# A change to a kernel

A Trainium2 kernel in raw Bass for eight cores. Each change is traced through the code before it is run; then its result is given, and at the end why.

## The inputs

From the reference program:

~~~python
kernel_name = 'mk_rec_standalone_d1_rec_r8_72dab2'
~~~

The reference program's inputs, by name, type and shape, before any split over the cores:

~~~text
r_categorical_input: int32 [2048, 26]
L0_rec_numerical_input: float32 [2048, 13]
L0_rec_emb_tables: float32 [26, 12500, 32]
L0_rec_alphas: float32 [3, 845]
L0_rec_cross_bias: float32 [3, 845]
L0_rec_W1: float32 [845, 1024]
L0_rec_b1: float32 [1024]
L0_rec_W2: float32 [1024, 512]
L0_rec_b2: float32 [512]
L0_rec_W3: float32 [512, 256]
L0_rec_b3: float32 [256]
L0_rec_Wc: float32 [1101, 1]
L0_rec_bc: float32 [1]
~~~

## The kernel

This version passes the check below.

~~~python
import concourse.bass as bass
from concourse import mybir
from contextlib import ExitStack
CORES = 8
P = 128
def chunk_cuts(tables, emb_width):
    per = P // emb_width
    return [0, *range(per - 1, tables, per), tables]
def build(B, TABLES, VOCAB, EMB, NUMS, H1, H2, H3, CROSS):
    fp32, fp32r, i32 = mybir.dt.float32, mybir.dt.float32r, mybir.dt.int32
    ALU = mybir.AluOpType
    ACT = mybir.ActivationFunctionType
    AX = mybir.AxisListType
    TILES = B // P
    assert TILES == 2 and B == TILES * P
    M1, M3 = H1 // P, H3 // P
    BANK = 512
    HALVES = H1 // BANK
    assert HALVES == 2
    M_PER_HALF = M1 // HALVES
    cuts = chunk_cuts(TABLES, EMB)
    CHUNKS = len(cuts) - 1
    VECS = 2 * CROSS + 1
    DOTS = CROSS + 1
    W_COL = CROSS
    NUM_AT = cuts[1] * EMB
    ONE_AT = NUM_AT + NUMS
    assert ONE_AT < P
    B3_AT = CHUNKS * VECS
    WCH_AT = B3_AT + M3
    BC_AT = WCH_AT + M3
    SMALL = BC_AT + 1
    SMALL_AT = TILES * TABLES
    NUMS_AT = SMALL_AT + SMALL
    FIRST = NUMS_AT + TILES * NUMS
    BETA01, BETA02, BETA12, GAMMA0, GAMMA1, GAMMA2, B3WC = range(7)
    TOTAL, ONE_BETA01, ONE_BETA12 = range(7, 10)
    BIAS_DOTS = ((CROSS + 1, 1), (CROSS + 1, 2), (CROSS + 2, 2),
                 (CROSS + 1, W_COL), (CROSS + 2, W_COL), (CROSS + 3, W_COL))
    W1_CUTS = (0, 1, CHUNKS)
    W2_LOADS = 2
    M_PER_LOAD = M1 // W2_LOADS
    W2_PIECES = ((), (0,), (1, 2), (3, 4), (5, 6))
    W2_LAST = (7,)
    AHEAD, FREE_CHUNKS = 2, 5
    PARTS = ((0, H2 // 2), (H2 // 2, H2))
    def tables(k):
        return range(cuts[k], cuts[k + 1])
    def width(k):
        return ONE_AT + 1 if k == 0 else len(tables(k)) * EMB
    def column(t):
        k = max(k for k in range(CHUNKS) if cuts[k] <= t)
        return k * P + (t - cuts[k]) * EMB
    XW = (CHUNKS - 1) * P + width(CHUNKS - 1)
    DOTS_CUT = (CHUNKS - 2) * P
    nc = bass.Bass("TRN2", target_bir_lowering=False)
    def given(name, shape, dt=fp32):
        return nc.dram_tensor(name, shape, dt, kind="ExternalInput").ap()
    first = given("first", [P, FIRST])
    emb = given("emb", [TABLES, VOCAB, EMB])
    w1 = given("w1", [P, CHUNKS, H1])
    w2 = given("w2", [P, M1, H2])
    dot_vecs = given("dot_vecs", [P, DOTS, XW])
    w3T_b2 = given("w3T_b2", [P, M3 + 1, H2])
    out = nc.dram_tensor("out", [1, B], fp32, kind="ExternalOutput").ap()
    rows = emb.rearrange("t v e -> (t v) e")
    ctx = ExitStack()
    def sb(name, shape, dt=fp32):
        return ctx.enter_context(nc.sbuf_tensor(name, shape, dt))
    def pb(name):
        return ctx.enter_context(nc.psum_tensor(name, [P, BANK], fp32))
    def sem(name):
        return ctx.enter_context(nc.semaphore(name))
    with ctx:
        first_sb = sb("first_sb", [P, FIRST])
        cat_sb = first_sb[:, 0:SMALL_AT].bitcast(i32)
        small_sb = first_sb[:, SMALL_AT:NUMS_AT]
        nums_sb = first_sb[:, NUMS_AT:FIRST].rearrange("p (t n) -> p t n", n=NUMS)
        table_no = sb("table_no", [P, TILES, TABLES])
        clipped = sb("clipped", [P, TILES, TABLES])
        lifted = sb("lifted", [P, TILES, TABLES])
        idx = sb("idx", [P, TILES, TABLES], i32)
        x = sb("x", [P, TILES, CHUNKS * P])
        xT = sb("xT", [P, CHUNKS, B])
        h = sb("h", [P, TILES, H1])
        h0_turned = sb("h0_turned", [P, H1])
        h_hi = sb("h_hi", [P, H1], fp32r)
        h_lo = sb("h_lo", [P, H1], fp32r)
        w1_sb = sb("w1_sb", [P, CHUNKS, H1])
        w2_sb = sb("w2_sb", [P, M1, H2])
        w2_hi = sb("w2_hi", [P, M1, H2], fp32r)
        w2_lo = sb("w2_lo", [P, M1, H2], fp32r)
        dot_vecs_sb = sb("dot_vecs_sb", [P, DOTS, XW])
        prod = sb("prod", [P, DOTS, XW])
        w3T_sb = sb("w3T_sb", [P, M3 + 1, H2])
        b2_sb = w3T_sb[:, M3, :]
        vecs = small_sb[:, 0:B3_AT].rearrange("p (k v) -> p k v", v=VECS)
        ident = sb("ident", [P, P])
        ones = sb("ones", [P, P])
        warm = sb("warm", [P, 1])
        wch_rep = sb("wch_rep", [P, M3, P])
        head_bc = sb("head_bc", [P, H2])
        bias_prod = sb("bias_prod", [P, 7, CHUNKS])
        bias_part = sb("bias_part", [P, 7])
        cst = sb("cst", [P, 10])
        relu2 = sb("relu2", [P, TILES, H2])
        dots_sb = sb("dots_sb", [P, TILES, DOTS])
        rest_dots = sb("rest_dots", [P, DOTS])
        p1, p2, p3, cross, crossed = (sb(n, [P, TILES]) for n in ("p1", "p2", "p3", "cross", "crossed"))
        deep = sb("deep", [P, TILES + 1])
        prob = sb("prob", [1, B])
        acc1 = [[pb(f"acc1_{j}_{b}") for b in range(HALVES)] for j in range(TILES)]
        turned = pb("turned")
        hT = [pb(f"hT_{b}") for b in range(HALVES)]
        w2_hi_ps = hT
        acc2_0 = pb("acc2_0")
        acc2_a, acc2_b = acc1[0]
        sums = acc2_0[:, 0:7]
        head_ps = acc2_0
        row = turned[0:1, 0:B]
        first_in = sem("first_in")
        nums_set = sem("nums_set")
        dot_vecs_in = sem("dot_vecs_in")
        w1_in = [sem(f"w1_in{i}") for i in range(len(W1_CUTS) - 1)]
        w2_in = [sem(f"w2_in{i}") for i in range(W2_LOADS)]
        w3_in = sem("w3_in")
        tables_numbered = sem("tables_numbered")
        pads_set = sem("pads_set")
        ident_zero = sem("ident_zero")
        ident_set = sem("ident_set")
        ones_set = sem("ones_set")
        idx_step = sem("idx_step")
        idx_ready = sem("idx_ready")
        landed = [[sem(f"landed{j}_{k}") for k in range(CHUNKS)] for j in range(TILES)]
        wch_spread = sem("wch_spread")
        bias_step = sem("bias_step")
        bias_part_ready = sem("bias_part_ready")
        sums_done = sem("sums_done")
        cst_step = sem("cst_step")
        head_done = sem("head_done")
        head_ready = sem("head_ready")
        b2_set = sem("b2_set")
        transposed = sem("transposed")
        xT_ready = sem("xT_ready")
        l1_done = sem("l1_done")
        h_ready = [[sem(f"h_ready{j}_{b}") for b in range(HALVES)] for j in range(TILES)]
        hT_done = sem("hT_done")
        hT_copied = sem("hT_copied")
        hi_ready = sem("hi_ready")
        lo_ready = sem("lo_ready")
        w2_hi_ready = sem("w2_hi_ready")
        w2_hi_copied = sem("w2_hi_copied")
        w2_lo_ready = sem("w2_lo_ready")
        l2_done = sem("l2_done")
        deep_ready = sem("deep_ready")
        dots_ready = [sem(f"dots_ready{j}") for j in range(TILES)]
        dots_summed = sem("dots_summed")
        cross_step = sem("cross_step")
        crossed_ready = sem("crossed_ready")
        row_done = sem("row_done")
        prob_ready = sem("prob_ready")
        stored = sem("stored")
        block = ctx.enter_context(nc.Block())
        def half(b):
            return slice(b * BANK, (b + 1) * BANK)
        @block.sync
        def _(sp):
            sp.dma_start(first_sb[:, :], first).then_inc(first_in, 16)
            for i, (lo, hi) in enumerate(zip(W1_CUTS[:-1], W1_CUTS[1:])):
                sp.dma_start(w1_sb[:, lo:hi, :], w1[:, lo:hi, :]).then_inc(w1_in[i], 16)
                if i == 0:
                    sp.dma_start(w3T_sb[:, :, :], w3T_b2).then_inc(w3_in, 16)
            for i in range(W2_LOADS):
                part = slice(i * M_PER_LOAD, (i + 1) * M_PER_LOAD)
                sp.dma_start(w2_sb[:, part, :], w2[:, part, :]).then_inc(w2_in[i], 16)
            sp.dma_start(dot_vecs_sb[:, :, :], dot_vecs).then_inc(dot_vecs_in, 16)
            sp.dma_start(out, prob[:, :])._wait_ge(prob_ready, 1).then_inc(stored, 16)
            sp.wait_ge(stored, 16)
        @block.gpsimd
        def _(pool):
            pool.iota(table_no[:, :, :], pattern=[[0, TILES], [1, TABLES]], base=0, channel_multiplier=0,
                      allow_small_or_imprecise_dtypes=True).then_inc(tables_numbered, 1)
            pool.memset(ident[:, :], 0.0).then_inc(ident_zero, 1)
            pool.memset(x[:, :, ONE_AT:ONE_AT + 1], 1.0).then_inc(pads_set, 1)
            pool.memset(x[:, :, ONE_AT + 1:P], 0.0).then_inc(pads_set, 1)
            pool.affine_select(out=ident[:, :], in_=ident[:, :], compare_op=ALU.not_equal, fill=1.0,
                               base=0, pattern=[[-1, P]], channel_multiplier=1
                               )._wait_ge(ident_zero, 1).then_inc(ident_set, 1)
            for j in range(TILES):
                for k in range(CHUNKS):
                    if j * CHUNKS + k >= FREE_CHUNKS:
                        pool.wait_ge(transposed, j * CHUNKS + k - AHEAD + 1)
                    if j == 0 and k < 2:
                        pool.wait_ge(idx_ready, k + 1)
                    for t in tables(k):
                        pool.indirect_dma_start(
                            out=x[:, j, column(t):column(t) + EMB], out_offset=None, in_=rows,
                            in_offset=bass.IndirectOffsetOnAxis(ap=idx[:, j, t:t + 1], axis=0),
                        ).then_inc(landed[j][k], 16)
        @block.scalar
        def _(act):
            act.wait_ge(ones_set, 1)
            act.activation(warm[:, :], ones[:, 0:1], ACT.Sigmoid)
            act.wait_ge(first_in, 16)
            act.activation(x[:, :, NUM_AT:ONE_AT], nums_sb, ACT.Copy).then_inc(nums_set, 1)
            for c in range(M3):
                act.activation(wch_rep[:, c, :], ones[:, :], ACT.Copy,
                               scale=small_sb[:, WCH_AT + c:WCH_AT + c + 1]).then_inc(wch_spread, 1)
            act.activation(head_bc[:, :], head_ps[:, :], ACT.Copy)._wait_ge(head_done, 1).then_inc(head_ready, 1)
            act.activation(acc2_0[:, :], b2_sb[:, :], ACT.Copy)._wait_ge(head_ready, 1).then_inc(b2_set, 1)
            for m in range(M1):
                if m % M_PER_LOAD == 0:
                    act.wait_ge(w2_in[m // M_PER_LOAD], 16)
                act.activation(w2_hi[:, m, :], w2_sb[:, m, :], ACT.Copy).then_inc(w2_hi_ready, 1)
                if m >= len(w2_hi_ps):
                    act.wait_ge(w2_lo_ready, m - len(w2_hi_ps) + 1)
                act.activation(w2_hi_ps[m % len(w2_hi_ps)][:, :], w2_hi[:, m, :].bitcast(fp32),
                               ACT.Copy)._wait_ge(w2_hi_ready, m + 1).then_inc(w2_hi_copied, 1)
            def relu1(j, b):
                act.activation(h[:, j, half(b)], acc1[j][b][:, :], ACT.Relu
                               )._wait_ge(l1_done, j * HALVES + b + 1).then_inc(h_ready[j][b], 1)
            def high(b):
                act.activation(h_hi[:, half(b)], hT[b][:, :], ACT.Relu
                               )._wait_ge(hT_done, HALVES + b + 1).then_inc(hi_ready, 1)
            for b in range(HALVES):
                relu1(0, b)
            for b in range(HALVES):
                act.activation(h0_turned[:, half(b)], hT[b][:, :], ACT.Copy)._wait_ge(hT_done, b + 1).then_inc(hT_copied, 1)
            for acc, (lo, hi) in zip((acc2_a, acc2_b), PARTS):
                act.activation(acc[:, 0:hi - lo], b2_sb[:, lo:hi], ACT.Copy).then_inc(b2_set, 1)
            act.activation(h[:, 1, half(0)], acc1[1][0][:, :], ACT.Copy)._wait_ge(l1_done, HALVES + 1).then_inc(h_ready[1][0], 1)
            for b in range(HALVES):
                high(b)
            act.activation(prob[:, :], row, ACT.Sigmoid)._wait_ge(row_done, 1).then_inc(prob_ready, 1)
        @block.tensor
        def _(pe):
            pe.wait_ge(ones_set, 1)
            pe.matmul(sums, ones[:, :], bias_part[:, :], start=True, stop=True
                      )._wait_ge(bias_part_ready, 1).then_inc(sums_done, 1)
            def turn(j, k):
                if j == 0 and k == 0:
                    pe.wait_ge(nums_set, 1)
                    pe.wait_ge(pads_set, 2)
                n = width(k)
                pe.transpose(turned[0:n, 0:P], x[:, j, k * P:k * P + n], ident[:, :]
                             )._wait_ge(landed[j][k], 16 * len(tables(k))).then_inc(transposed, 1)
            def layer1(j, k):
                last = CHUNKS - 1 if j == 0 else CHUNKS - 2
                if j == 0 and k in W1_CUTS:
                    pe.wait_ge(w1_in[W1_CUTS.index(k)], 16)
                n = width(k)
                for b in range(HALVES):
                    mm = pe.matmul(acc1[j][b][:, :], xT[0:n, k, j * P:(j + 1) * P], w1_sb[0:n, k, half(b)],
                                   start=(k == 0), stop=(k == last))
                    if b == 0:
                        mm._wait_ge(xT_ready, j * CHUNKS + k + 1)
                    if k == last:
                        mm.then_inc(l1_done, 1)
            def turn_h(b):
                pe.wait_ge(w2_lo_ready, M1 - HALVES + b + 1)
                for i in range(M_PER_HALF):
                    m = b * M_PER_HALF + i
                    mm = pe.transpose(hT[b][:, i * P:(i + 1) * P], h[:, 0, m * P:(m + 1) * P], ident[:, :])
                    if i == 0:
                        mm._wait_ge(h_ready[0][b], 1)
                mm.then_inc(hT_done, 1)
            def turn_sums(b):
                for i in range(M_PER_HALF):
                    m = b * M_PER_HALF + i
                    mm = pe.matmul(hT[b][:, i * P:(i + 1) * P], h[:, 1, m * P:(m + 1) * P], ident[:, :], start=(i == 0),
                                   stop=False, skip_group_check=True)
                    if i == 0:
                        mm._wait_ge(h_ready[1][b], 1)
            def add_last_chunk(b):
                k = CHUNKS - 1
                n = width(k)
                for i in range(M_PER_HALF):
                    m = b * M_PER_HALF + i
                    mm = pe.matmul(hT[b][:, i * P:(i + 1) * P], w1_sb[0:n, k, m * P:(m + 1) * P], xT[0:n, k, P:B],
                                   start=False, stop=(i == M_PER_HALF - 1), skip_group_check=True)
                    if b == 0 and i == 0:
                        mm._wait_ge(xT_ready, TILES * CHUNKS)
                mm.then_inc(hT_done, 1)
            def layer2_0(ms):
                for m in ms:
                    mm = pe.matmul(acc2_0[:, :], h0_turned[:, m * P:(m + 1) * P], w2_sb[:, m, :], start=False,
                                   stop=(m == M1 - 1), skip_group_check=True)
                    if m % M_PER_HALF == 0:
                        mm._wait_ge(hT_copied, m // M_PER_HALF + 1)
                    if m == M1 - 1:
                        mm.then_inc(l2_done, 1)
            def layer2(ms, acc, lo, hi, first, last):
                which = ms[0] // M_PER_HALF + 1
                for m in ms:
                    for w in (w2_hi, w2_lo):
                        mm = pe.matmul(acc[:, 0:hi - lo], h_hi[:, m * P:(m + 1) * P], w[:, m, lo:hi], start=False,
                                       stop=False, skip_group_check=True)
                        if first and m == ms[0] and w is w2_hi:
                            mm._wait_ge(hi_ready, which)
                for m in ms:
                    mm = pe.matmul(acc[:, 0:hi - lo], h_lo[:, m * P:(m + 1) * P], w2_hi[:, m, lo:hi], start=False,
                                   stop=(last and m == ms[-1]), skip_group_check=True)
                    if first and m == ms[0]:
                        mm._wait_ge(lo_ready, which)
                if last:
                    mm.then_inc(l2_done, 1)
            def to_row(column, j, start, stop):
                return pe.matmul(row[:, j * P:(j + 1) * P], column, ident[:, :], start=start, stop=stop,
                                 skip_group_check=True)
            pe.wait_ge(cst_step, 1)
            pe.wait_ge(wch_spread, M3)
            for c in range(M3):
                mm = pe.matmul(head_ps[:, :], wch_rep[:, c, :], w3T_sb[:, c, :], start=(c == 0), stop=(c == M3 - 1))
                if c == 0:
                    mm._wait_ge(w3_in, 16)
            mm.then_inc(head_done, 1)
            pe.wait_ge(ident_set, 1)
            for k in range(CHUNKS):
                turn(0, k)
                layer1(0, k)
            for k in range(CHUNKS):
                if k == CHUNKS - 1:
                    layer2_0(W2_LAST)
                    for b in range(HALVES):
                        turn_sums(b)
                turn(1, k)
                if k < HALVES:
                    turn_h(k)
                if k == 1:
                    pe.wait_ge(b2_set, 1)
                if k < len(W2_PIECES):
                    layer2_0(W2_PIECES[k])
                if k < CHUNKS - 1:
                    layer1(1, k)
            for b in range(HALVES):
                add_last_chunk(b)
            to_row(crossed[:, 0:1], 0, True, False)._wait_ge(crossed_ready, 1)
            to_row(deep[:, 0:1], 0, False, True)._wait_ge(deep_ready, 1)
            both = [*zip((acc2_a, acc2_b), PARTS)]
            pe.wait_ge(b2_set, 1 + len(both))
            for acc, part in both:
                layer2([*range(M_PER_HALF)], acc, *part, part is PARTS[0], False)
            for acc, part in both:
                layer2([*range(M_PER_HALF, M1)], acc, *part, part is PARTS[0], True)
            to_row(crossed[:, 1:2], 1, False, False)._wait_ge(crossed_ready, TILES)
            for part in range(len(PARTS)):
                mm = to_row(deep[:, 1 + part:2 + part], 1, False, part == len(PARTS) - 1)
                mm._wait_ge(deep_ready, TILES + part)
            mm.then_inc(row_done, 1)
        @block.vector
        def _(dve):
            nc.vector.memset(ones[:, :], 1.0).then_inc(ones_set, 1)
            dve.wait_ge(first_in, 16)
            flat = [cat_sb, *(t[:, :, :].rearrange("p t c -> p (t c)") for t in (clipped, lifted, table_no, idx))]
            for i, part in enumerate((slice(0, cuts[1]), slice(cuts[1], TILES * TABLES))):
                given_no, clip, lift, number, at = (t[:, part] for t in flat)
                nc.vector.tensor_scalar(clip, given_no, float(VOCAB - 1), float(-VOCAB),
                                        ALU.min, ALU.max).then_inc(idx_step, 1)
                step = nc.vector.scalar_tensor_tensor(lift, given_no, 0.0, number, ALU.is_lt, ALU.add)
                if i == 0:
                    step._wait_ge(tables_numbered, 1)
                step.then_inc(idx_step, 1)
                nc.vector.scalar_tensor_tensor(at, lift, float(VOCAB), clip, ALU.mult, ALU.add
                                               )._wait_ge(idx_step, 2 * (i + 1)).then_inc(idx_ready, 1)
            nc.vector.memset(bias_prod[:, :, :], 0.0).then_inc(bias_step, 1)
            dve.wait_ge(bias_step, 1)
            for i, (u, v) in enumerate(BIAS_DOTS):
                nc.vector.tensor_tensor(bias_prod[:, i, :], vecs[:, :, u], vecs[:, :, v], ALU.mult).then_inc(bias_step, 1)
            nc.vector.tensor_tensor(bias_prod[:, B3WC, 0:M3], small_sb[:, B3_AT:B3_AT + M3],
                                    small_sb[:, WCH_AT:WCH_AT + M3], ALU.mult).then_inc(bias_step, 1)
            nc.vector.tensor_reduce(bias_part[:, :], bias_prod[:, :, :], AX.X, ALU.add
                                    )._wait_ge(bias_step, 1 + len(BIAS_DOTS) + 1).then_inc(bias_part_ready, 1)
            nc.vector.tensor_copy(cst[:, 0:7], sums)._wait_ge(sums_done, 1).then_inc(cst_step, 1)
            nc.vector.scalar_tensor_tensor(cst[:, TOTAL:TOTAL + 1], cst[:, GAMMA2:GAMMA2 + 1], cst[:, B3WC:B3WC + 1],
                                           small_sb[:, BC_AT:BC_AT + 1], ALU.add, ALU.add
                                           )._wait_ge(cst_step, 1).then_inc(cst_step, 1)
            for plus_one, of in ((ONE_BETA01, BETA01), (ONE_BETA12, BETA12)):
                nc.vector.tensor_scalar(cst[:, plus_one:plus_one + 1], cst[:, of:of + 1], 1.0, None,
                                        ALU.add).then_inc(cst_step, 1)
            def const(i):
                return cst[:, i:i + 1]
            def copy_turned(j, k):
                n = width(k)
                nc.vector.tensor_copy(xT[0:n, k, j * P:(j + 1) * P], turned[0:n, 0:P]
                                      )._wait_ge(transposed, j * CHUNKS + k + 1).then_inc(xT_ready, 1)
            def dots(j, first, last, into):
                if j == 0:
                    dve.wait_ge(dot_vecs_in, 16)
                for d in range(DOTS):
                    nc.vector.scalar_tensor_tensor(prod[:, d, first:last], x[:, j, first:last], 1.0,
                                                   dot_vecs_sb[:, d, first:last], ALU.mult, ALU.mult,
                                                   accum_out=into[:, d:d + 1]).then_inc(dots_ready[j], 1)
            def low(b):
                nc.vector.scalar_tensor_tensor(h_lo[:, half(b)], hT[b][:, :], 0.0, h_hi[:, half(b)].bitcast(fp32),
                                               ALU.max, ALU.subtract)._wait_ge(hi_ready, b + 1).then_inc(lo_ready, 1)
            def low2(m):
                nc.vector.tensor_tensor(w2_lo[:, m, :], w2_sb[:, m, :], w2_hi_ps[m % len(w2_hi_ps)][:, :],
                                        ALU.subtract)._wait_ge(w2_hi_copied, m + 1).then_inc(w2_lo_ready, 1)
            def deep_share(j, share, acc, lo, hi, done):
                dve.wait_ge(l2_done, done)
                nc.vector.scalar_tensor_tensor(relu2[:, j, lo:hi], acc[:, 0:hi - lo], 0.0,
                                               head_bc[:, lo:hi], ALU.max, ALU.mult,
                                               accum_out=share).then_inc(deep_ready, 1)
            def cross_layers(j):
                STEPS = 6
                dot = [dots_sb[:, j, d:d + 1] for d in range(DOTS)]
                q1, q2, q3, q = (a[:, j:j + 1] for a in (p1, p2, p3, cross))
                nc.vector.tensor_scalar(q1, dot[0], 1.0, None, ALU.add).then_inc(cross_step, 1)
                nc.vector.tensor_scalar(q2, dot[1], q1, const(ONE_BETA01), ALU.mult, ALU.add
                                        )._wait_ge(cross_step, j * STEPS + 1).then_inc(cross_step, 1)
                nc.vector.tensor_scalar(q3, dot[2], q1, const(BETA02), ALU.mult, ALU.add).then_inc(cross_step, 1)
                nc.vector.tensor_scalar(q, dot[3], q1, const(GAMMA0), ALU.mult, ALU.add).then_inc(cross_step, 1)
                nc.vector.tensor_scalar(q3, q3, q2, const(ONE_BETA12), ALU.mult, ALU.add
                                        )._wait_ge(cross_step, j * STEPS + 4).then_inc(cross_step, 1)
                nc.vector.tensor_scalar(q, q, q2, const(GAMMA1), ALU.mult, ALU.add).then_inc(cross_step, 1)
                nc.vector.tensor_scalar(crossed[:, j:j + 1], q, q3, const(TOTAL), ALU.mult, ALU.add
                                        )._wait_ge(cross_step, j * STEPS + 6).then_inc(crossed_ready, 1)
            low2_beside = [(), (), (), (0, 1), (2, 3, 4), (5, 6, 7), ()]
            assert [*sum(low2_beside, ())] == [*range(M1)] and len(low2_beside) == CHUNKS
            for k in range(CHUNKS):
                copy_turned(0, k)
                for m in low2_beside[k]:
                    low2(m)
            for k in range(CHUNKS):
                if k == CHUNKS - 1:
                    nc.vector.tensor_copy(h[:, 1, half(1)], acc1[1][1][:, :]
                                          )._wait_ge(l1_done, TILES * HALVES).then_inc(h_ready[1][1], 1)
                copy_turned(1, k)
                if k == 1:
                    dots(0, 0, XW, dots_sb[:, 0, :])
                elif k == 3:
                    dve.wait_ge(dots_ready[0], DOTS)
                    dve.wait_ge(cst_step, 4)
                    cross_layers(0)
                elif k == 4:
                    dots(1, 0, DOTS_CUT, dots_sb[:, 1, :])
            dve.wait_ge(head_ready, 1)
            deep_share(0, deep[:, 0:1], acc2_0, 0, H2, 1)
            for b in range(HALVES):
                low(b)
            dots(1, DOTS_CUT, XW, rest_dots)
            nc.vector.tensor_tensor(dots_sb[:, 1, :], dots_sb[:, 1, :], rest_dots[:, :], ALU.add
                                    )._wait_ge(dots_ready[1], 2 * DOTS).then_inc(dots_summed, 1)
            dve.wait_ge(dots_summed, 1)
            cross_layers(1)
            deep_share(1, deep[:, 1:2], acc2_a, *PARTS[0], 2)
            deep_share(1, deep[:, 2:3], acc2_b, *PARTS[1], 3)
    return nc
def kernel(r_categorical_input, L0_rec_numerical_input, L0_rec_emb_tables, L0_rec_alphas, L0_rec_cross_bias,
           L0_rec_W1, L0_rec_b1, L0_rec_W2, L0_rec_b2, L0_rec_W3, L0_rec_b3, L0_rec_Wc, L0_rec_bc):
    import numpy as np
    from concourse.bass_utils import run_bass_kernel_spmd
    cat, num, emb = (np.asarray(a) for a in (r_categorical_input, L0_rec_numerical_input, L0_rec_emb_tables))
    alphas, cross_bias = np.asarray(L0_rec_alphas), np.asarray(L0_rec_cross_bias)
    W1, b1, W2, b2 = (np.asarray(a) for a in (L0_rec_W1, L0_rec_b1, L0_rec_W2, L0_rec_b2))
    W3, b3, Wc, bc = (np.asarray(a) for a in (L0_rec_W3, L0_rec_b3, L0_rec_Wc, L0_rec_bc))
    rows = cat.shape[0] // CORES
    tiles = rows // P
    tables, vocab, emb_width = emb.shape
    D, H1 = W1.shape
    H2, H3 = W3.shape
    cuts = chunk_cuts(tables, emb_width)
    embs, nums = tables * emb_width, num.shape[1]
    chunk_rows = [[*range(lo * emb_width, hi * emb_width)] for lo, hi in zip(cuts[:-1], cuts[1:])]
    chunk_rows[0] += range(embs, D)
    def by_chunk(a):
        padded = np.zeros((P, len(cuts) - 1, a.shape[1]), np.float32)
        for k, at in enumerate(chunk_rows):
            padded[:len(at), k] = a[at]
        return padded
    w1 = by_chunk(W1)
    w1[len(chunk_rows[0]), 0] = b1
    vecs = by_chunk(np.concatenate([alphas, Wc[:D].T, cross_bias], axis=0).T)
    used = (len(cuts) - 2) * P + len(chunk_rows[-1])
    dot_vecs = vecs[:, :, :alphas.shape[0] + 1].transpose(2, 1, 0).reshape(alphas.shape[0] + 1, -1)[:, :used]
    small = np.concatenate([vecs.reshape(P, -1), b3.reshape(-1, P).T, Wc[D:].reshape(-1, P).T,
                            np.repeat(bc.reshape(1, 1), P, axis=0)], axis=1)
    shared = {
        "emb": np.ascontiguousarray(emb), "w1": w1,
        "w2": np.ascontiguousarray(W2.reshape(-1, P, H2).transpose(1, 0, 2)),
        "dot_vecs": np.ascontiguousarray(np.repeat(dot_vecs[None], P, axis=0)),
        "w3T_b2": np.concatenate([W3.T.reshape(-1, P, H2).transpose(1, 0, 2),
                                  np.repeat(b2.reshape(1, 1, H2), P, axis=0)], axis=1),
    }
    in_maps = []
    for c in range(CORES):
        mine = slice(c * rows, (c + 1) * rows)
        indices = cat[mine].reshape(tiles, P, tables).transpose(1, 0, 2).reshape(P, -1)
        numbers = num[mine].reshape(tiles, P, nums).transpose(1, 0, 2).reshape(P, -1)
        in_maps.append({**shared, "first": np.concatenate([np.ascontiguousarray(indices, np.int32).view(np.float32),
                                                           small, numbers], axis=1)})
    nc = build(rows, tables, vocab, emb_width, num.shape[1], H1, H2, H3, alphas.shape[0])
    res = run_bass_kernel_spmd(nc, in_maps, core_ids=list(range(CORES)))
    return np.concatenate([res.results[c]["out"].reshape(rows, 1) for c in range(CORES)], axis=0)
~~~

## The check

Each version is built for the chip and then run in the instruction-level simulator with its race detector on. The run must end, and the outputs must be finite and agree with the reference within bounds. A version can fail by a data race, a semaphore race, a deadlock, NaN or inf, wrong values, a read of memory that it has not written, or a refusal by the build. The simulator fills memory that was never written with NaN and refuses most reads of bytes that still belong to an earlier tile.

## Change 1, to the kernel above

~~~diff
--- before.py
+++ after.py
@@ -112,7 +112,6 @@
         acc1 = [[pb(f"acc1_{j}_{b}") for b in range(HALVES)] for j in range(TILES)]
         turned = pb("turned")
         hT = [pb(f"hT_{b}") for b in range(HALVES)]
-        w2_hi_ps = hT
         acc2_0 = pb("acc2_0")
         acc2_a, acc2_b = acc1[0]
         sums = acc2_0[:, 0:7]
@@ -149,7 +148,6 @@
         hi_ready = sem("hi_ready")
         lo_ready = sem("lo_ready")
         w2_hi_ready = sem("w2_hi_ready")
-        w2_hi_copied = sem("w2_hi_copied")
         w2_lo_ready = sem("w2_lo_ready")
         l2_done = sem("l2_done")
         deep_ready = sem("deep_ready")
@@ -161,6 +159,8 @@
         prob_ready = sem("prob_ready")
         stored = sem("stored")
         block = ctx.enter_context(nc.Block())
+        def w2_part(i):
+            return slice(i * M_PER_LOAD, (i + 1) * M_PER_LOAD)
         def half(b):
             return slice(b * BANK, (b + 1) * BANK)
         @block.sync
@@ -171,8 +171,7 @@
                 if i == 0:
                     sp.dma_start(w3T_sb[:, :, :], w3T_b2).then_inc(w3_in, 16)
             for i in range(W2_LOADS):
-                part = slice(i * M_PER_LOAD, (i + 1) * M_PER_LOAD)
-                sp.dma_start(w2_sb[:, part, :], w2[:, part, :]).then_inc(w2_in[i], 16)
+                sp.dma_start(w2_sb[:, w2_part(i), :], w2[:, w2_part(i), :]).then_inc(w2_in[i], 16)
             sp.dma_start(dot_vecs_sb[:, :, :], dot_vecs).then_inc(dot_vecs_in, 16)
             sp.dma_start(out, prob[:, :])._wait_ge(prob_ready, 1).then_inc(stored, 16)
             sp.wait_ge(stored, 16)
@@ -208,14 +207,9 @@
                                scale=small_sb[:, WCH_AT + c:WCH_AT + c + 1]).then_inc(wch_spread, 1)
             act.activation(head_bc[:, :], head_ps[:, :], ACT.Copy)._wait_ge(head_done, 1).then_inc(head_ready, 1)
             act.activation(acc2_0[:, :], b2_sb[:, :], ACT.Copy)._wait_ge(head_ready, 1).then_inc(b2_set, 1)
-            for m in range(M1):
-                if m % M_PER_LOAD == 0:
-                    act.wait_ge(w2_in[m // M_PER_LOAD], 16)
-                act.activation(w2_hi[:, m, :], w2_sb[:, m, :], ACT.Copy).then_inc(w2_hi_ready, 1)
-                if m >= len(w2_hi_ps):
-                    act.wait_ge(w2_lo_ready, m - len(w2_hi_ps) + 1)
-                act.activation(w2_hi_ps[m % len(w2_hi_ps)][:, :], w2_hi[:, m, :].bitcast(fp32),
-                               ACT.Copy)._wait_ge(w2_hi_ready, m + 1).then_inc(w2_hi_copied, 1)
+            for i in range(W2_LOADS):
+                act.activation(w2_hi[:, w2_part(i), :], w2_sb[:, w2_part(i), :], ACT.Copy
+                               )._wait_ge(w2_in[i], 16).then_inc(w2_hi_ready, 1)
             def relu1(j, b):
                 act.activation(h[:, j, half(b)], acc1[j][b][:, :], ACT.Relu
                                )._wait_ge(l1_done, j * HALVES + b + 1).then_inc(h_ready[j][b], 1)
@@ -257,7 +251,6 @@
                     if k == last:
                         mm.then_inc(l1_done, 1)
             def turn_h(b):
-                pe.wait_ge(w2_lo_ready, M1 - HALVES + b + 1)
                 for i in range(M_PER_HALF):
                     m = b * M_PER_HALF + i
                     mm = pe.transpose(hT[b][:, i * P:(i + 1) * P], h[:, 0, m * P:(m + 1) * P], ident[:, :])
@@ -334,14 +327,16 @@
                     layer1(1, k)
             for b in range(HALVES):
                 add_last_chunk(b)
-            to_row(crossed[:, 0:1], 0, True, False)._wait_ge(crossed_ready, 1)
-            to_row(deep[:, 0:1], 0, False, True)._wait_ge(deep_ready, 1)
             both = [*zip((acc2_a, acc2_b), PARTS)]
             pe.wait_ge(b2_set, 1 + len(both))
+            pe.wait_ge(w2_lo_ready, W2_LOADS)
             for acc, part in both:
                 layer2([*range(M_PER_HALF)], acc, *part, part is PARTS[0], False)
             for acc, part in both:
                 layer2([*range(M_PER_HALF, M1)], acc, *part, part is PARTS[0], True)
+                if part is PARTS[0]:
+                    to_row(crossed[:, 0:1], 0, True, False)._wait_ge(crossed_ready, 1)
+                    to_row(deep[:, 0:1], 0, False, True)._wait_ge(deep_ready, 1)
             to_row(crossed[:, 1:2], 1, False, False)._wait_ge(crossed_ready, TILES)
             for part in range(len(PARTS)):
                 mm = to_row(deep[:, 1 + part:2 + part], 1, False, part == len(PARTS) - 1)
@@ -384,7 +379,7 @@
                 nc.vector.tensor_copy(xT[0:n, k, j * P:(j + 1) * P], turned[0:n, 0:P]
                                       )._wait_ge(transposed, j * CHUNKS + k + 1).then_inc(xT_ready, 1)
             def dots(j, first, last, into):
-                if j == 0:
+                if j == 1 and first == 0:
                     dve.wait_ge(dot_vecs_in, 16)
                 for d in range(DOTS):
                     nc.vector.scalar_tensor_tensor(prod[:, d, first:last], x[:, j, first:last], 1.0,
@@ -393,9 +388,10 @@
             def low(b):
                 nc.vector.scalar_tensor_tensor(h_lo[:, half(b)], hT[b][:, :], 0.0, h_hi[:, half(b)].bitcast(fp32),
                                                ALU.max, ALU.subtract)._wait_ge(hi_ready, b + 1).then_inc(lo_ready, 1)
-            def low2(m):
-                nc.vector.tensor_tensor(w2_lo[:, m, :], w2_sb[:, m, :], w2_hi_ps[m % len(w2_hi_ps)][:, :],
-                                        ALU.subtract)._wait_ge(w2_hi_copied, m + 1).then_inc(w2_lo_ready, 1)
+            def low2(i):
+                nc.vector.tensor_tensor(w2_lo[:, w2_part(i), :], w2_sb[:, w2_part(i), :],
+                                        w2_hi[:, w2_part(i), :].bitcast(fp32), ALU.subtract
+                                        )._wait_ge(w2_hi_ready, i + 1).then_inc(w2_lo_ready, 1)
             def deep_share(j, share, acc, lo, hi, done):
                 dve.wait_ge(l2_done, done)
                 nc.vector.scalar_tensor_tensor(relu2[:, j, lo:hi], acc[:, 0:hi - lo], 0.0,
@@ -415,27 +411,25 @@
                 nc.vector.tensor_scalar(q, q, q2, const(GAMMA1), ALU.mult, ALU.add).then_inc(cross_step, 1)
                 nc.vector.tensor_scalar(crossed[:, j:j + 1], q, q3, const(TOTAL), ALU.mult, ALU.add
                                         )._wait_ge(cross_step, j * STEPS + 6).then_inc(crossed_ready, 1)
-            low2_beside = [(), (), (), (0, 1), (2, 3, 4), (5, 6, 7), ()]
-            assert [*sum(low2_beside, ())] == [*range(M1)] and len(low2_beside) == CHUNKS
             for k in range(CHUNKS):
                 copy_turned(0, k)
-                for m in low2_beside[k]:
-                    low2(m)
+                if 1 <= k <= W2_LOADS:
+                    low2(k - 1)
             for k in range(CHUNKS):
                 if k == CHUNKS - 1:
                     nc.vector.tensor_copy(h[:, 1, half(1)], acc1[1][1][:, :]
                                           )._wait_ge(l1_done, TILES * HALVES).then_inc(h_ready[1][1], 1)
                 copy_turned(1, k)
-                if k == 1:
+                if k == CHUNKS - 3:
+                    dots(1, 0, DOTS_CUT, dots_sb[:, 1, :])
+                elif k == CHUNKS - 2:
+                    dve.wait_ge(dots_ready[1], DOTS)
                     dots(0, 0, XW, dots_sb[:, 0, :])
-                elif k == 3:
-                    dve.wait_ge(dots_ready[0], DOTS)
-                    dve.wait_ge(cst_step, 4)
-                    cross_layers(0)
-                elif k == 4:
-                    dots(1, 0, DOTS_CUT, dots_sb[:, 1, :])
             dve.wait_ge(head_ready, 1)
             deep_share(0, deep[:, 0:1], acc2_0, 0, H2, 1)
+            dve.wait_ge(dots_ready[0], DOTS)
+            dve.wait_ge(cst_step, 4)
+            cross_layers(0)
             for b in range(HALVES):
                 low(b)
             dots(1, DOTS_CUT, XW, rest_dots)
~~~

### Trace

1. The hunks, in order.
 - The alias `w2_hi_ps = hT` goes, so banks hT_0 and hT_1 lose one use.
 - Semaphore `w2_hi_copied` goes.
 - Helper `w2_part(i)` appears, and the sync loads of w2 use it.
 - The scalar loop over M1 becomes two wide copies into `w2_hi`, touching w2_in and w2_hi_ready.
 - `turn_h` loses its wait on w2_lo_ready.
 - PE gains `pe.wait_ge(w2_lo_ready, W2_LOADS)`, and tile 0's two `to_row` calls move into the second layer2 loop (bank turned; crossed_ready, deep_ready).
 - The dot_vecs_in wait moves to `j == 1 and first == 0`.
 - `low2` reads SBUF `w2_hi` over four blocks at once.
 - Vector issues low2(0) and low2(1) at k = 1 and 2, dots(1) at k = 4, dots(0) at k = 5, and cross_layers(0) after deep_share(0).

2. Names and slices. `low2_beside` had 7 entries and was asserted equal to CHUNKS, and its pieces covered 8 blocks, so CHUNKS = 7, M1 = 8, M_PER_LOAD = 4. `w2_part(0)` is 0:4 and `w2_part(1)` is 4:8, the slices the loads used before. The helper is defined before any block body. No printed use of `w2_hi_ps` or `w2_hi_copied` remains.

3. New operands. The copy `act.activation(w2_hi[:, w2_part(i), :], w2_sb[:, w2_part(i), :], ACT.Copy` is SBUF to SBUF. H2 is 512: the b2 copy fills the 512-wide acc2_0 from H2 columns. That makes 2048 elements per partition, under the 64K free-dimension limit that the Trainium skill's ScalarE page gives. `low2` has two SBUF inputs, both starting at partition 0, so the different-quadrant hang on the VectorE page does not apply. Shapes are [P,4,512] throughout. Bitcasting fp32r to fp32 keeps the element size, and `low` does the same with h_hi. The output w2_lo keeps its fp32r dtype.

4. Who orders `low2`'s reads? It waits `w2_hi_ready >= i + 1`. Scalar increments once per copy, and copy i waits `w2_in[i] >= 16`. For i = 0 the value 1 can only come from copy 0; for i = 1 the value 2 needs both. Because copy i finished after its load landed, w2_sb part i is covered as well. Each load has its own semaphore, so no partial DMA count can stand in for another.

5. Does layer2_0 now read `w2_sb` before it lands? The removed `pe.wait_ge(w2_lo_ready, M1 - HALVES + b + 1)` used to imply both loads. The first use is at k = 1: `W2_PIECES[1] = (0,)`, where m = 0 waits `hT_copied >= 1`. That increment is on the scalar copy into h0_turned, which waits hT_done 1; turn_h(0) in turn waits h_ready[0][0], from relu1(0,0). In the scalar program relu1 stands after both w2_hi copies, whose waits on w2_in[0] and w2_in[1] must pass first on a FIFO queue. So both loads have landed before hT_copied becomes 1. Pieces (1,2), (3,4), (5,6) and last (7,) follow; m = 4 waits hT_copied 2.

6. Is hT free when turn_h writes it? The former Vector readers of those banks are gone, and no printed instruction writes hT before turn_h(0). Next, turn_sums overwrites hT after h0_turned was copied: PE has by then passed hT_copied 2 at m = 4, so both scalar reads are finished. After that `high(b)` waits hT_done 3 and 4 and `low(b)` waits hi_ready b+1, so scalar and Vector read the same bank in sequence. While high(1) reads hT_1, low(0) reads hT_0.

7. layer2 reads w2_hi and w2_lo. `pe.wait_ge(w2_lo_ready, W2_LOADS)` means 2, which both low2 calls supply, and each follows its w2_hi copy. The old code's only PE wait on `w2_lo_ready` stood in turn_h; the replacement precedes the first layer2 matmul.

8. The moved `to_row` pair. First, bank turned: Vector's last read is copy_turned(1,6), raising xT_ready to 14, and add_last_chunk waits `TILES * CHUNKS` = 14. The start=True write therefore follows it. Accumulation: crossed 0 clears the quadrant's bits in that bank and writes columns 0..127, and deep 0 adds. Tile 1's crossed matmul has start=False into columns 128..255, whose bits are clear, so it overwrites; two deep shares then add. The layer2 groups being interleaved live in acc1[0][0] and acc1[0][1], other banks, so no bits are lost. Those accumulators keep set bits from layer1, and the b2 seed is added onto.

9. Can the pair deadlock? PE has already finished part 0 of layer2, which needed lo_ready 2. On Vector, cross_layers(0) and deep_share(0) both precede low(0), so crossed_ready 1 and deep_ready 1 need nothing later from PE. l2_done counts 1, 2, 3 by layer2_0, part 0 and part 1; deep_share thresholds are 1, 2, 3. PE's waits on deep_ready of 1, 2, 3 match increments issued in that order.

10. Vector's first loop. low2(0) sits after copy_turned(0,1). It waits on scalar, which waits on head_done and the loads. Head matmuls come before PE's first turn and need cst_step, wch_spread and w3_in, all issued before this loop. PE stalls at `xT_ready` 3 until Vector continues, but nothing on scalar up to the second w2_hi copy needs layer1. No cycle forms.

11. Is dot_vecs_sb read before its wait? At k = 4 = CHUNKS - 3, dots(1, 0, DOTS_CUT) runs first, meets `j == 1 and first == 0` and waits 16. dots(0) at k = 5 and the remainder call come later on the same engine. For x, DOTS_CUT is 5·128, chunks 0..4 of tile 1; copy_turned(1,4) waited transposed 12, and each transpose waited for its landed count. Tile 0 is complete by then.

12. Overlap in `prod`: dots(1) writes columns 0:640, and dots(0) writes 0:XW over them. The line `dve.wait_ge(dots_ready[1], DOTS)` requires 4 completions, and only the first dots(1) has been issued, so it means exactly those. The later dots(1, DOTS_CUT, XW) overlaps dots(0), which `dve.wait_ge(dots_ready[0], DOTS)` has completed. The sum then waits dots_ready[1] 8.

13. cross_layers(0) after deep_share(0). cst_step reaches 4 by one copy, TOTAL and two plus-one columns. Tile 0 raises cross_step to 6 and tile 1 uses thresholds 7, 10 and 12, still in program order 0 then 1. dots_sb tile 0 is complete through dots_ready[0]. Arithmetic is unchanged, with the same hi/lo split.

14. Last chunk: the Vector copy of acc1[1][1] needs l1_done 4, from layer1(1,5), fed by copy_turned(1,5) before it. dots(0) between them needs no PE progress. PE then gets h_ready[1][1], reaches turn(1,6), and Vector proceeds.

15. Weighing. No open fault remains. The riskiest new access is layer2_0 reading w2_sb at k = 1 without a direct wait; `mm._wait_ge(hT_copied, m // M_PER_HALF + 1)` closes it, through scalar queue order behind the `w2_in` waits. A remaining risk is a detector that does not follow that transitive chain. The forecast is that the version passes.

Verdict before the run: it passes the check (chance of passing: 88 in 100).

### Result

The version passed the check.

## Why change 1 passed

A near version failed with a data race:

~~~text
RaceCondition: Single-core race (core 0)
WRITE(prod) without proper synchronization with prior op WRITE(prod) which is DVE instruction #35, but this WRITE is only synchronized with DVE instructions through #34.
Prior Instruction I-381 : DVE TensorScalarPtr out=[dt.float32@prod_set:[[3456, 128], [1, 640]], dt.float32@dots_sb_set+4:[[8, 128], [1, 1]]] in=[dt.float32@x_set+896:[[1792, 128], [1, 640]], 1, dt.float32@dot_vecs_sb_set:[[3456, 128], [1, 640]]] op0=AluOpType.mult reverse0=False op1=AluOpType.mult reverse1=False apply_transpose=False is_tensor_scalar_addr=False is_scalar_tensor_tensor=True is_tensor_tensor_scan=False negate_second_output=False  update:S[dots_ready1]++1
[cut]
~~~

From that version to this one:

~~~diff
--- before.py
+++ after.py
@@ -424,4 +424,5 @@
                     dots(1, 0, DOTS_CUT, dots_sb[:, 1, :])
                 elif k == CHUNKS - 2:
+                    dve.wait_ge(dots_ready[1], DOTS)
                     dots(0, 0, XW, dots_sb[:, 0, :])
             dve.wait_ge(head_ready, 1)
~~~

The change lets both tiles' dot products use the same columns of `prod` back to back. In the second chunk loop `dots(1, 0, DOTS_CUT, dots_sb[:, 1, :])` writes columns 0 to 639 at `k == CHUNKS - 3`, and `dots(0, 0, XW, dots_sb[:, 0, :])` writes over them one pass later. Between them Vector runs only `copy_turned(1, k)` at `k == CHUNKS - 2`, and it does not wait for the first products. The line that keeps this right is `dve.wait_ge(dots_ready[1], DOTS)`: four increments exist by then, one for each of the first dot products.

The near version differs by that line alone. Its message names a WRITE(prod) after DVE instruction #35, whose output is `prod` with 640 columns and which updates `dots_ready1`, while the later write is "only synchronized with DVE instructions through #34". The deciding rule: a second Vector write to the same bytes needs a wait or an explicit drain covering the first, and Vector's queue order does not supply it. The old order, tile 0 first, had `dve.wait_ge(dots_ready[0], DOTS)` in the same role.

The trace in hindsight. The forecast was right. Step 12 decided it: it named the overlap in `prod` and closed it with the wait that the near version lacks.

Step 15 ranked the early `w2_sb` read as the riskiest; the near version's failure shows that the `prod` overlap rests on a single wait. Step 15's open doubt, a detector that does not follow the transitive chain from `w2_in` through `hT_copied`, is settled for the simulator by the pass. How the chip treats that chain is not run.

To carry over. When a change reorders Vector instructions that share a scratch output such as `prod`, check that a semaphore wait or an explicit drain covers the earlier write before the later one overlaps it, even on the same engine.
